# A change to a kernel

A Trainium2 kernel in raw Bass. Each change is traced through the code before it is run; then its result is given, and at the end why.

## The inputs

From the reference program:

~~~python
kernel_name = 'mk_vit_tower_cls_d1_tok_img768_r4_34ed23'
~~~

The reference program's inputs, by name, type and shape:

~~~text
x: float32 [16, 128, 128, 3]
cls_tok: float32 [1, 1, 192]
L0_tok_W: float32 [768, 192]
L0_tok_b: float32 [192]
L0_attn_Wq: float32 [12, 192, 16]
L0_attn_Wk: float32 [12, 192, 16]
L0_attn_Wv: float32 [12, 192, 16]
L0_attn_bq: float32 [12, 16]
L0_attn_bk: float32 [12, 16]
L0_attn_bv: float32 [12, 16]
L0_attn_Wo: float32 [192, 192]
L0_attn_bo: float32 [192]
L0_ffn_slot_params: float32 [192, 8, 4]
L0_ffn_scale: float32 []
L0_ffn_W_down: float32 [8, 192, 24]
L0_ffn_b_down: float32 [8, 24]
L0_ffn_W_up: float32 [8, 24, 192]
L0_ffn_b_up: float32 [8, 192]
~~~

## The kernel

This version passes the check below. Parts that the changes do not touch are left out, as marked.

~~~python
from contextlib import ExitStack
import concourse.bass as bass
from concourse import mybir
F32 = mybir.dt.float32
BF16 = mybir.dt.bfloat16
ALU = mybir.AluOpType
ACT = mybir.ActivationFunctionType
AX = mybir.AxisListType
B, NPATCH, D, PIX = 16, 64, 192, 768
HEADS, HD = 12, 16
TOK = NPATCH + 1
EXPERTS, SLOTS, HID = 8, 4, 24
NS = EXPERTS * SLOTS
PAIRS = B // 2
KC = 2
DC = D // KC
PC = PIX // 128
HC = HEADS // KC
HP = HEADS // 2
HPC = HP // KC
VW = 2 * HD + 2
QW = 32
NG = EXPERTS // 4
GROUPS = B // 4
EARLY_IMAGES = B - 4
ACT_HEADS = 3
SM_SCALE = HD ** -0.5
LN_EPS = 1e-5
L2_EPS = 1e-6
MASKED = -1e30
FIELDS_A = [("cls", D), ("btok", D), ("bq", KC), ("bk", KC), ("scale", 1)]
FIELDS_B = [("wq", KC * D), ("wk", KC * D), ("wv", KC * D)]
FIELDS_D = [("bo", D), ("bv", D)]
FIELDS_C = [("wo", KC * D), ("slots", KC * NS), ("wdown", KC * EXPERTS * QW), ("wup", NG * D), ("bdown", NG), ("bup", D)]
def width(fields):
    return sum(n for _, n in fields)
def offsets(fields):
    at, out = 0, {}
    for name, n in fields:
        out[name] = (at, n)
        at += n
    return out
def vit_tower_kernel(nc, xt, wtok, pack_a, pack_b, pack_d, pack_c, out_tok, out_cls):
    with ExitStack() as ctx:
        def sb(name, shape, dt=F32):
            return ctx.enter_context(nc.sbuf_tensor(name, shape, dt))
        def sem(name):
            return ctx.enter_context(nc.semaphore(name))
# ... lines 49 to 62 left out
        def field(name):
            for tile, fields in ((pa, FIELDS_A), (pb, FIELDS_B), (pc, FIELDS_C), (pd, FIELDS_D)):
                if name in offsets(fields):
                    a, n = offsets(fields)[name]
                    return tile[:, a:a + n]
# ... lines 68 to 117 left out
        disp = sb("disp", [64, 129])
        disp_t = sb("disp_t", [128, 64])
        disp_cls = sb("disp_cls", [64, 64])
        h_all = sb("h_all", [128, PAIRS, D])
# ... lines 122 to 148 left out
        bank = [ctx.enter_context(nc.psum_tensor(f"bank{i}", [128, 512], F32)) for i in (4, 5, 6, 7)]
        s_ps = ctx.enter_context(nc.psum_tensor("s_ps", [128, KC, 512], F32))
        pt_ps = ctx.enter_context(nc.psum_tensor("pt_ps", [128, 2, 512], F32))
        qx_ps, kl_ps, vm_ps, o_ps = bank
        cls_ps = pt_ps[:, 0, :]
        cls_end_ps = s_ps[:, 1, :]
# ... lines 155 to 165 left out
        (tok_done, ln1t_done, qk_done, v_done, s_done, pta_done, ptb_done, pv_done, ot_done, wo_done, xnt_done,
         ll_done, dc_done, xx_done) = (sem(n) for n in (
             "tok_done", "ln1t_done", "qk_done", "v_done", "s_done", "pta_done", "ptb_done", "pv_done", "ot_done",
             "wo_done", "xnt_done", "ll_done", "dc_done", "xx_done"))
        (h_ready, hbo_ready, ln1_step, ln1t_ready, q_ready, k_ready, km_act_ready, km_dve_ready, v_ready, smax_ready, ssub_ready,
         probs_ready, pta_ready, ptb_ready, pinv_ready, ctx_ready, ctxt_ready, h1_ready, ln2_step, xnt_ready,
         cmax_ready, cexp_ready, cinv_ready, comb_ready, dmax_ready, dexp_ready, dinv_ready, disp_ready,
         dcls_ready, dispt_ready, combt_ready, slots_ready) = (sem(n) for n in (
             "h_ready", "hbo_ready", "ln1_step", "ln1t_ready", "q_ready", "k_ready", "km_act_ready", "km_dve_ready",
             "v_ready",
             "smax_ready", "ssub_ready", "probs_ready", "pta_ready", "ptb_ready", "pinv_ready", "ctx_ready",
             "ctxt_ready", "h1_ready", "ln2_step", "xnt_ready", "cmax_ready", "cexp_ready", "cinv_ready",
             "comb_ready", "dmax_ready", "dexp_ready", "dinv_ready", "disp_ready", "dcls_ready", "dispt_ready",
             "combt_ready", "slots_ready"))
        passed = sem("passed")
        hid_done, hid_ready, ys_done, ys_ready, y_done, y_ready, yc_done, yc_ready, out_sp, out_act = (sem(n) for n in (
            "hid_done", "hid_ready", "ys_done", "ys_ready", "y_done", "y_ready", "yc_done", "yc_ready",
            "out_sp", "out_act"))
        SLOT_STEPS = 10
        WAIT_INPUTS, WAIT_NORM1, WAIT_COPY, WAIT_NORM2, WAIT_SOFTMAX, WAIT_ROUTING = (
            15, 8, 6, 13, 8, 20)
        IDENT, POWERS, HEAD_MASK, CAUSAL, CLS_HEADS, SLOT_MASK, CONSTANTS = 2, 5, 8, 12, 15, 18, 23
# ... lines 188 to 191 left out
        CLS = {name: i + 1 for i, name in enumerate(names)}
        def has(eng, s, n):
            if not isinstance(n, int) or n > 0:
                eng.wait_ge(s, n)
        def settled(eng):
            eng.sem_inc(passed, 1)
        def capped(n):
            return min(n, PAIRS) if isinstance(n, int) else n
        def all_slots(eng, run):
            def peeled(first, end):
                for t in range(first, end):
                    run(t, lambda k: 0 <= t + k < PAIRS)
            peeled(1, 2)
            with eng.Fori(2, PAIRS - 2) as t:
                run(t, lambda k: True)
            peeled(PAIRS - 2, PAIRS - 1)
        EARLY_CHUNKS = 4
        PC_PARTS = [slice(0, PC // 2), slice(PC // 2, PC)]
# ... lines 210 to 227 left out
        def _(pool):
            made = [0]
            def then(instruction):
                made[0] += 1
                instruction.then_inc(const_a, 1)
                pool.wait_ge(const_a, made[0])
            def keep(tile, compare, fill, base, pattern, channel):
                then(pool.affine_select(out=tile, in_=tile, compare_op=compare, fill=fill, base=base,
                                        pattern=pattern, channel_multiplier=channel))
# ... lines 237 to 252 left out
            def late_masks():
                then(pool.memset(slot_mask[:, :], 0.0))
                for b in range(2):
                    then(pool.memset(slot_mask[NS * b:NS * b + NS, 64 * (1 - b):64 * (1 - b) + 64], MASKED))
                then(pool.memset(cls_row_mask[:, :, :], 1.0))
                for b in range(4):
                    keep(cls_row_mask[NS * b:NS * b + NS], ALU.is_equal, 0.0, -b, [[-4, GROUPS], [1, B]], 0)
                assert made[0] == CONSTANTS
            def power(dst, src, exponents, step, n):
                pool.wait_ge(step, n)
                pool.tensor_tensor(dst, src, exponents, ALU.pow).then_inc(step, 1)
            def norm1_power(p):
                power(ln1_rstd[:, 1:2], ln1_rstd[:, 0:1], powers[:, 0:1], ln1_step, LN1_STEPS * p + 3)
            def residual(p):
                pool.wait_ge(h_ready, p + 1)
                pool.tensor_tensor(h_all[:, p, :], h_tok[:, :], b_o, ALU.add).then_inc(hbo_ready, 1)
            def norm2_powers(p):
                power(ln2_s[:, 2:4], ln2_s[:, 0:2], powers[:, 1:3], ln2_step, LN2_STEPS * p + 3)
            def cls_share(p):
                pool.wait_ge(disp_ready, p + 1)
                has(pool, xx_done, p)
                settled(pool)
                pool.tensor_scalar(disp_cls[:, :], ident[0:64, 0:64], disp[:, 128:129], None,
                                   ALU.mult).then_inc(dcls_ready, 1)
            def slot(t, there):
                norm2_powers(t - 1)
                if there(2):
                    norm1_power(t + 2)
                    residual(t + 2)
                cls_share(t - 1)
# ... lines 283 to 299 left out
        def _(pe):
            mm, tr = pe.matmul, pe.transpose
            def two_transposes(dst, src, rows):
                for kc in range(KC):
                    last = tr(dst[0:DC, kc * rows:(kc + 1) * rows], src[0:rows, kc * DC:(kc + 1) * DC],
                              ident[0:rows, 0:rows])
                return last
            def two_chunks(dst, lhs, rhs, first=True):
                for kc in range(KC):
                    last = mm(dst, lhs(kc), rhs(kc), start=first and kc == 0, stop=kc == KC - 1)
                return last
            def keep_clock(n, bank):
                for _ in range(n):
                    mm(bank[:, 0:2 * 128], idle[:, 0:128], idle[:, :], start=True, stop=True)
            def cls_part(result):
# ... lines 315 to 329 left out
                if result == "xn_turned":
                    pe.wait_ge(cls_step, CLS["xn"])
                    pe.wait_ge(q_ready, 2)
                    two_transposes(qx_ps, cls_xn, 64).then_inc(cls_step, 1)
                if result == "logits":
                    two_chunks(cls_end_ps[0:64, 0:NS], lambda k: cls_xn_t[:, k, :], lambda k: slot_dirs[:, k, 0, :])\
# ... lines 336 to 340 left out
            def queries_and_keys(p, early):
                if early:
                    pe.wait_ge(ln1t_ready, p + 1)
                    has(pe, combt_ready, p - 2)
                    has(pe, ctxt_ready, p - 1)
                for m in range(KC):
                    q_rhs = lambda k: ln1_t[:, k, :, 1:TOK]
                    k_rhs = lambda k: ln1_t[:, k, :, :]
                    two_chunks(qx_ps[0:DC, m * 128:(m + 1) * 128], lambda k: w_q[:, k, m * DC:(m + 1) * DC], q_rhs)
                    last = two_chunks(kl_ps[0:DC, m * 2 * TOK:(m + 1) * 2 * TOK],
                                      lambda k: w_k[:, k, m * DC:(m + 1) * DC], k_rhs)
                last.then_inc(qk_done, 1)
            def embedding(p, bank, first=False, chunks=range(PC)):
                if chunks.start == 0:
                    if not first:
                        pe.wait_ge(in_next, 16 * p)
                    has(pe, slots_ready, p - 3)
                    has(pe, v_ready, p - 1)
                x = xt_first if first else xt_next
                for c in chunks:
                    for i, part in enumerate(PC_PARTS):
                        if first and c == part.start:
                            pe.wait_ge(in_wt[i], 16)
                            pe.wait_ge(in_first[i], 16)
# ... lines 365 to 367 left out
            def values(p):
                has(pe, h_ready, capped(p + 2))
                two_chunks(vm_ps[0:64, 0:D], lambda k: ln1_t[:, k, 0, 1:TOK], lambda k: w_v[:, k, :])
                two_chunks(vm_ps[64:128, 0:D], lambda k: ln1_t[:, k, 1, 1:TOK], lambda k: w_v[:, k, :])\
                    .then_inc(v_done, 1)
            def scores(p, m, early):
                if m == 0:
                    if early and p == 0:
                        pe.wait_ge(const_a, CAUSAL)
                    pe.wait_ge(km_act_ready, p + 1)
# ... lines 378 to 387 left out
            def turn_probs(p):
                for m, turned in enumerate((pta_done, ptb_done)):
                    pe.wait_ge(probs_ready, KC * p + m + 1)
                    for i in range(HPC):
                        h = m * HC + 2 * i
                        last = tr(pt_ps[:, m, i * 128:(i + 1) * 128],
                                  probs[:, h:h + 2, :].rearrange("p h j -> p (h j)"), ident[:, :])
                    if m == KC - 1:
                        last = tr(pt_ps[0:HEADS, m, HPC * 128:(HPC + 1) * 128], probs_cls[:, :], ident[:, :])
                    last.then_inc(turned, 1)
            def context(p, early):
                pe.wait_ge(ptb_ready, p + 1)
                if early:
                    has(pe, h1_ready, p)
                    pe.wait_ge(v_ready, p + 1)
                if early and p == 0:
                    pe.wait_ge(cls_values, 1)
                mm(o_ps[:, 0:HP * VW], probs_cls_t[:, :], cls_v_heads[:, :, :].rearrange("h p w -> h (p w)"),
# ... lines 406 to 412 left out
            def turn_context(p, bank):
                pe.wait_ge(ctx_ready, p + 1)
                two_transposes(bank, ctx_n, 128).then_inc(ot_done, 1)
            def turn_norm1(p):
                pe.wait_ge(ln1_step, LN1_STEPS * (p + 1))
                has(pe, ctx_ready, p - 1)
                two_transposes(o_ps, ln1, 128).then_inc(ln1t_done, 1)
            def projection(p, early):
                has(pe, ln1t_ready, capped(p + 3))
                if early:
                    pe.wait_ge(ctxt_ready, p + 1)
                two_chunks(o_ps[:, 0:D], lambda k: ctx_t[:, k, :], lambda k: w_o[:, k, :]).then_inc(wo_done, 1)
            def turn_norm2(p, tokens, bank):
                pe.wait_ge(ln2_step, LN2_STEPS * (p + 1))
                has(pe, q_ready, capped(p + 3))
                two_transposes(bank, tokens, 128).then_inc(xnt_done, 1)
            def logits(p, early):
                pe.wait_ge(xnt_ready, p + 1)
                if early:
                    has(pe, k_ready, capped(p + 3))
                if early and p == 0:
                    pe.wait_ge(cls_xn_col, 1)
                    pe.wait_ge(const_a, SLOT_MASK)
                    pe.wait_ge(slot_step, SLOT_STEPS)
                two_chunks(kl_ps[:, 0:NS], lambda k: xn_t[:, k, 0:128], lambda k: slot_dirs[:, k, 0, :])
                mm(kl_ps[0:64, 64:64 + 129], ident_b[0:64, 0:64], slot_mask[:, :], start=True, stop=False)
                two_chunks(kl_ps[0:64, 64:64 + 129],
                           lambda k: slot_dirs[:, k, :, :].rearrange("p b s -> p (b s)"),
                           lambda k: xn_t[:, k, :], first=False).then_inc(ll_done, 1)
            def turn_weights(p):
                pe.wait_ge(disp_ready, p + 1)
                settled(pe)
                tr(qx_ps[:, 128:256], comb[:, :, :, :].rearrange("p c b s -> p (c b s)"), ident[:, :])
                tr(qx_ps[:, 0:64], disp[:, 0:128], ident[0:64, 0:64]).then_inc(dc_done, 1)
            def slot_inputs(p, tokens):
                pe.wait_ge(dispt_ready, p + 1)
                pe.wait_ge(dcls_ready, p + 1)
                has(pe, v_ready, capped(p + 3))
                for kc in range(KC):
                    mm(vm_ps[0:DC, kc * 64:(kc + 1) * 64], tokens[:, kc * DC:(kc + 1) * DC], disp_t[:, :],
                       start=True, stop=False)
                    last = mm(vm_ps[0:DC, kc * 64:(kc + 1) * 64], cls_xn[:, kc * DC:(kc + 1) * DC],
                              disp_cls[:, :], start=False, stop=True)
                last.then_inc(xx_done, 1)
            def slot(t, there):
                early = isinstance(t, int)
                if early and t == 1:
                    pe.wait_ge(cls_xn_col, 1)
                if there(1):
                    queries_and_keys(t + 1, early)
                if there(2):
                    embedding(t + 2, vm_ps)
                else:
                    pe.wait_ge(slots_ready, PAIRS - 3)
                    pe.wait_ge(v_ready, PAIRS - 1)
                    keep_clock(WAIT_NORM2, vm_ps)
                turn_norm2(t - 1, xn, qx_ps)
                turn_probs(t)
                logits(t - 1, early)
                context(t, early)
                values(t + 1)
                scores(t + 1, 0, early)
                turn_weights(t - 1)
                turn_context(t, kl_ps)
                if there(2):
                    turn_norm1(t + 2)
                scores(t + 1, 1, early)
                slot_inputs(t - 1, xn)
                projection(t, early)
            def hidden_units(images):
                for n in range(EXPERTS):
                    g, j = divmod(n, 4)
                    at = g * 64 + images.start * SLOTS
                    last = two_chunks(hid_ps[32 * j:32 * j + 32, at:at + len(images) * SLOTS],
                                      lambda k: w_down[:, k, n, :],
                                      lambda k: slots_t[:, k, images.start:images.stop, n * SLOTS:(n + 1) * SLOTS])
                last.then_inc(hid_done, 1)
            def slot_outputs(c):
                for g in range(NG):
                    if c == GROUPS - 1:
                        pe.wait_ge(hid_ready, EXPERTS + 4 * (g + 1))
                    last = mm(ys_bank[c][:, 0:D],
                              hidden[:, g, 4 * c:4 * c + 4, :, :].rearrange("p b e s -> p (b e s)"),
                              w_up[:, g, :], start=g == 0, stop=g == NG - 1)
                last.then_inc(ys_done, 1)
            def token_outputs(p):
                pe.wait_ge(combt_ready, p + 1)
                if p == 0:
                    pe.wait_ge(h1_ready, PAIRS)
                pe.wait_ge(ys_ready, max(p // 2 + 1, min(p + 1, len(y_bank))))
                has(pe, y_ready, p + 1 - len(y_bank))
                half = slice(64 * (p % 2), 64 * (p % 2) + 64)
                mm(y_bank[p % 3][:, 0:D], comb_t[half, p, :], y_slots[half, p // 2, :], start=True, stop=True)\
                    .then_inc(y_done, 1)
            def cls_outputs(c):
                pe.wait_ge(ys_ready, c + 1)
                last = mm(yc_ps[0:B, 0:D], cls_comb_t[:, c, :], y_slots[:, c, :], start=c == 0, stop=c == GROUPS - 1)
                if c == GROUPS - 1:
                    last.then_inc(yc_done, 1)
            pe.wait_ge(idle_ready, 1)
            keep_clock(WAIT_INPUTS, vm_ps)
            embedding(0, tok_first_ps, True)
            embedding(1, tok_second_ps)
            keep_clock(WAIT_NORM1, qx_ps)
            pe.wait_ge(const_a, IDENT)
            turn_norm1(0)
            cls_part("ln_turned")
            keep_clock(WAIT_COPY, qx_ps)
            pe.wait_ge(cls_step, CLS["ln_t"])
            pe.wait_ge(in_b, 16)
            queries_and_keys(0, True)
            turn_norm1(1)
            values(0)
            cls_part("v_ps")
            pe.wait_ge(q_ready, 1)
            pe.wait_ge(k_ready, 1)
            queries_and_keys(1, True)
            cls_part("v_turned")
            scores(0, 0, True)
            scores(0, 1, True)
            cls_part("wo_ps")
            embedding(2, vm_ps, chunks=range(0, EARLY_CHUNKS))
            pe.wait_ge(cls_bo, 1)
            turn_probs(0)
            embedding(2, vm_ps, chunks=range(EARLY_CHUNKS, PC))
            context(0, True)
            values(1)
            scores(1, 0, True)
            turn_context(0, kl_ps)
            cls_part("xn_turned")
            turn_norm1(2)
            scores(1, 1, True)
            projection(0, True)
            all_slots(pe, slot)
            pe.wait_ge(ssub_ready, KC * PAIRS)
            pe.wait_ge(slots_ready, EARLY_IMAGES // 2)
            hidden_units(range(0, EARLY_IMAGES))
            cls_part("logits")
            turn_probs(PAIRS - 1)
            pe.wait_ge(v_ready, PAIRS)
            keep_clock(WAIT_SOFTMAX, vm_ps)
            context(PAIRS - 1, True)
            turn_norm2(PAIRS - 2, xn, qx_ps)
            turn_context(PAIRS - 1, last_context_ps)
            logits(PAIRS - 2, True)
            cls_part("comb_turned")
            projection(PAIRS - 1, True)
            keep_clock(WAIT_ROUTING, vm_ps)
            turn_weights(PAIRS - 2)
            turn_norm2(PAIRS - 1, xn_last, last_norm2_ps)
            pe.wait_ge(cls_step, CLS["comb_t"])
            pe.wait_ge(hid_ready, EXPERTS)
            slot_outputs(0)
            logits(PAIRS - 1, True)
            slot_inputs(PAIRS - 2, xn)
            slot_outputs(1)
            slot_outputs(2)
            turn_weights(PAIRS - 1)
            token_outputs(0)
            keep_clock(WAIT_COPY, kl_ps)
            slot_inputs(PAIRS - 1, xn_last)
            token_outputs(1)
            keep_clock(WAIT_COPY, kl_ps)
            pe.wait_ge(slots_ready, PAIRS)
            hidden_units(range(EARLY_IMAGES, B))
            for p in range(2, EARLY_IMAGES // 2):
                token_outputs(p)
            cls_outputs(0)
            slot_outputs(GROUPS - 1)
            cls_outputs(1)
            cls_outputs(2)
            token_outputs(PAIRS - 2)
            token_outputs(PAIRS - 1)
            cls_outputs(GROUPS - 1)
        @block.vector
        def _(dve):
            dve.memset(table[:, :], 0.0)
            dve.memset(idle[:, :], 0.0).then_inc(idle_ready, 1)
            dve.memset(v_pairs[:, :, :, :], 0.0).then_inc(slot_step, 1)
            dve.memset(comb[:, :, :, :], 0.0).then_inc(slot_step, 1)
            dve.memset(hidden[:, :, :, :, :], 0.0).then_inc(hidden_zero, 1)
            dve.wait_ge(slot_step, 2)
            dve.memset(v_pairs[0:64, :, :, 2 * HD:2 * HD + 1], 1.0).then_inc(slot_step, 1)
            dve.memset(v_pairs[64:128, :, :, 2 * HD + 1:VW], 1.0).then_inc(slot_step, 1)
            def cls_statistics():
                dve.bn_stats(c_bn[:, :], cls_in[0:64]).then_inc(cls_step, 1)
                dve.wait_ge(cls_step, CLS["stats"])
                dve.bn_aggr(c_mv[:, :], c_bn[:, :]).then_inc(cls_step, 1)
                dve.wait_ge(cls_step, CLS["mean"])
                dve.tensor_scalar(c_rstd[:, 0:1], c_mv[:, 1:2], LN_EPS, None, ALU.add).then_inc(cls_step, 1)
            def cls_norm():
                dve.wait_ge(cls_step, CLS["rstd"])
                dve.tensor_scalar(cls_ln[:, :], cls_in[0:64], c_mv[:, 0:1], c_rstd[:, 1:2], ALU.subtract, ALU.mult)\
                   .then_inc(cls_step, 1)
            def cls_value():
                dve.wait_ge(in_d, 16)
                dve.wait_ge(cls_step, CLS["v_ps"])
                dve.tensor_tensor(cls_v[:, :], cls_ps[0:64, 0:D], b_v[0:64], ALU.add).then_inc(cls_step, 1)
                dve.wait_ge(cls_step, CLS["v"])
                dve.tensor_copy(cls_v_heads[:, :, 0:2 * HD], cls_v[0:HEADS].rearrange("h (p w) -> h p w", p=HP))\
                   .then_inc(cls_step, 1)
                dve.wait_ge(cls_step, CLS["v_heads"])
                dve.wait_ge(const_a, CLS_HEADS)
                dve.tensor_tensor(cls_v_heads[:, :, 0:2 * HD], cls_v_heads[:, :, 0:2 * HD],
                                  cls_head_mask[:, :, 0:2 * HD], ALU.mult)
                dve.tensor_copy(cls_v_heads[:, :, 2 * HD:VW], cls_head_mask[:, :, 2 * HD:VW])\
                   .then_inc(cls_values, 1)
            def norm2_variance(bn, mv, s, src, step, base):
                settled(dve)
                dve.bn_stats(bn[:, :], src).then_inc(step, 1)
                dve.wait_ge(step, base + 1)
                settled(dve)
                dve.bn_aggr(mv[:, :], bn[:, :]).then_inc(step, 1)
                dve.wait_ge(step, base + 2)
                dve.tensor_scalar(s[:, 0:1], mv[:, 1:2], LN_EPS, None, ALU.add)
                dve.tensor_scalar(s[:, 1:2], mv[:, 1:2], float(D), None, ALU.mult).then_inc(step, 1)
            def norm2_scaled(mv, s, src, dst, step, base):
                dve.wait_ge(step, base + 4)
                dve.tensor_scalar(s[:, 4:5], s[:, 2:3], L2_EPS, s[:, 3:4], ALU.mult, ALU.add).then_inc(step, 1)
                dve.wait_ge(step, base + 5)
                dve.reciprocal(s[:, 5:6], s[:, 4:5]).then_inc(step, 1)
                dve.wait_ge(step, base + 6)
                dve.tensor_scalar(dst, src, mv[:, 0:1], s[:, 5:6], ALU.subtract, ALU.mult).then_inc(step, 1)
            def cls_output():
                dve.wait_ge(cls_step, CLS["wo_ps"])
                dve.tensor_tensor(cls_h[:, :], cls_ps[0:64, 0:D], b_o[0:64], ALU.add).then_inc(cls_bo, 1)
                dve.wait_ge(cls_bo, 1)
                dve.tensor_tensor(cls_h[:, :], cls_h[:, :], cls_in[0:64], ALU.add).then_inc(cls_step, 1)
                dve.wait_ge(cls_step, CLS["h"])
                norm2_variance(c2_bn, c2_mv, c2_s, cls_h[:, :], cls_step, CLS["h"])
            def cls_norm2():
                norm2_scaled(c2_mv, c2_s, cls_h[:, :], cls_xn[:, :], cls_step, CLS["h"])
            def cls_largest_logit():
                dve.wait_ge(cls_step, CLS["logits"])
                dve.tensor_reduce(cc_max[:, :], cls_end_ps[0:64, 0:NS], AX.X, ALU.max, negate=True)\
                   .then_inc(cls_step, 1)
            def cls_weights():
                dve.wait_ge(cls_step, CLS["exp"])
                dve.reciprocal(cc_inv[:, :], cc_sum[:, :]).then_inc(cls_step, 1)
                dve.wait_ge(cls_step, CLS["inv"])
                dve.tensor_scalar(cc[:, :, :], cc_exp[:, :].unsqueeze(1).to_broadcast([64, 4, NS]), cc_inv[:, 0:1], None,
                                  ALU.mult).then_inc(cls_step, 1)
            def cls_rows():
                dve.wait_ge(cls_step, CLS["comb_turned"])
                dve.wait_ge(const_a, CONSTANTS)
                dve.tensor_scalar(cls_comb_t[:, :, :], cls_row_mask[:, :, :], cls_end_ps[:, 0:1], None, ALU.mult)\
                   .then_inc(cls_step, 1)
            def slot_squares():
                dve.wait_ge(in_c, 16)
                dve.tensor_tensor(slot_sq[:, :, :], slots_in, slots_in, ALU.mult).then_inc(slot_step, 1)
                dve.wait_ge(slot_step, 5)
                dve.tensor_reduce(slot_ss[:, :, :], slot_sq[:, :, :].rearrange("d k (n s) -> d k s n", s=SLOTS),
                                  AX.X, ALU.add).then_inc(slot_step, 1)
            def slot_directions():
                dve.wait_ge(slot_step, 7)
                dve.tensor_scalar(slot_ss[:, :, :], slot_ss[:, :, :], L2_EPS, None, ALU.add).then_inc(slot_step, 1)
                dve.wait_ge(slot_step, 8)
                dve.reciprocal(slot_inv[:, :, :], slot_ss[:, :, :]).then_inc(slot_step, 1)
                dve.wait_ge(slot_step, 9)
                dve.tensor_scalar(slot_inv[:, :, :], slot_inv[:, :, :], slot_scale[0:DC], None, ALU.mult)\
                   .then_inc(slot_inv_ready, 1)
                dve.wait_ge(slot_inv_ready, 1)
                for k in range(KC):
                    for b in range(2):
                        last = dve.tensor_tensor(
                            slot_dirs[:, k, b, :].rearrange("d (n s) -> d n s", s=SLOTS),
                            slots_in[:, k, :].rearrange("d (n s) -> d n s", s=SLOTS),
                            slot_inv[:, k, :].unsqueeze(1).to_broadcast([DC, EXPERTS, SLOTS]), ALU.mult)
                last.then_inc(slot_step, 1)
            def largest_scores(p):
                src = s_ps[:, :, 0:HC * TOK].rearrange("p m (h j) -> p m h j", j=TOK)
                for m in range(KC):
                    dve.wait_ge(s_done, KC * p + m + 1)
                    dve.tensor_reduce(s_max[:, m * HC:(m + 1) * HC], src[:, m], AX.X, ALU.max).then_inc(smax_ready, 1)
                for m in range(KC):
                    dve.wait_ge(smax_ready, KC * p + m + 1)
                    has(dve, probs_ready, KC * (p - 1) + m + 1)
                    dve.tensor_tensor(
                        s_sub[:, m * HC:(m + 1) * HC, :], src[:, m],
                        s_max[:, m * HC:(m + 1) * HC].unsqueeze(2).to_broadcast([128, HC, TOK]), ALU.subtract)\
                       .then_inc(ssub_ready, 1)
            def residual_and_variance(p):
                dve.wait_ge(wo_done, p + 1)
                dve.wait_ge(hbo_ready, p + 1)
                dve.tensor_tensor(h_all[:, p, :], o_ps[:, 0:D], h_all[:, p, :], ALU.add).then_inc(h1_ready, 1)
                dve.wait_ge(h1_ready, p + 1)
                norm2_variance(ln2_bn, ln2_mv, ln2_s, h_all[:, p, :], ln2_step, LN2_STEPS * p)
            def norm2(p, tokens):
                if tokens is xn:
                    has(dve, xx_done, p)
                norm2_scaled(ln2_mv, ln2_s, h_all[:, p, :], tokens[:, :], ln2_step, LN2_STEPS * p)
            def spread_keys(p, early):
                dve.wait_ge(k_ready, p + 1)
                has(dve, s_done, KC * p)
                if early and p == 0:
                    dve.wait_ge(const_a, HEAD_MASK)
                for h in range(ACT_HEADS, HC):
                    last = dve.tensor_scalar(k_heads[:, :, :, h, :],
                                             k_t[:, :, :].rearrange("d m (b j) -> d m b j", j=TOK),
                                             head_mask[:, h:h + 1], None, ALU.mult)
                last.then_inc(km_dve_ready, 1)
            def norm1_statistics(p, bank):
                dve.wait_ge(tok_done, p + 1)
                has(dve, hbo_ready, p)
                has(dve, ln1_step, LN1_STEPS * p)
                dve.tensor_tensor(h_tok[:, :], bank[:, 0:D], b_tok, ALU.add).then_inc(h_ready, 1)
                dve.wait_ge(h_ready, p + 1)
                dve.bn_stats(ln1_bn[:, :], h_tok[:, :]).then_inc(ln1_step, 1)
                dve.wait_ge(ln1_step, LN1_STEPS * p + 1)
                settled(dve)
                dve.bn_aggr(ln1_mv[:, :], ln1_bn[:, :]).then_inc(ln1_step, 1)
                dve.wait_ge(ln1_step, LN1_STEPS * p + 2)
                dve.tensor_scalar(ln1_rstd[:, 0:1], ln1_mv[:, 1:2], LN_EPS, None, ALU.add).then_inc(ln1_step, 1)
            def norm1(p):
                dve.wait_ge(ln1_step, LN1_STEPS * p + 4)
                has(dve, ln1t_done, p)
                dve.tensor_scalar(ln1[:, :], h_tok[:, :], ln1_mv[:, 0:1], ln1_rstd[:, 1:2],
                                  ALU.subtract, ALU.mult).then_inc(ln1_step, 1)
            def largest_logits(p):
                dve.wait_ge(ll_done, p + 1)
                has(dve, cexp_ready, p)
                has(dve, dexp_ready, p)
                dve.tensor_reduce(c_max[:, :], kl_ps[:, 0:NS], AX.X, ALU.max, negate=True).then_inc(cmax_ready, 1)
                dve.tensor_reduce(d_max[:, :], kl_ps[0:64, 64:64 + 129], AX.X, ALU.max, negate=True)\
                   .then_inc(dmax_ready, 1)
            def normalise_context(p):
                dve.wait_ge(pv_done, p + 1)
                o = o_ps[:, 0:HP * VW].rearrange("p (i w) -> p i w", w=VW)
                dve.reciprocal(p_inv[:, :].rearrange("p (i e) -> p i e", e=2), o[:, :, 2 * HD:VW])\
                   .then_inc(pinv_ready, 1)
                dve.wait_ge(pinv_ready, p + 1)
                has(dve, ot_done, p)
                dve.tensor_tensor(
                    ctx_n[:, :].rearrange("p (i e d) -> p i e d", e=2, d=HD),
                    o[:, :, 0:2 * HD].rearrange("p i (e d) -> p i e d", e=2),
                    p_inv[:, :].rearrange("p (i e) -> p i e", e=2).unsqueeze(3).to_broadcast([128, HP, 2, HD]),
                    ALU.mult).then_inc(ctx_ready, 1)
            def routing_weights(p):
                dve.wait_ge(cexp_ready, p + 1)
                dve.reciprocal(c_inv[:, :], c_sum[:, :]).then_inc(cinv_ready, 1)
                dve.wait_ge(dexp_ready, p + 1)
                dve.reciprocal(d_inv[:, :], d_sum[:, :]).then_inc(dinv_ready, 1)
                dve.wait_ge(cinv_ready, p + 1)
                has(dve, dc_done, p)
                has(dve, dcls_ready, p)
                for b in range(2):
                    rows = slice(64 * b, 64 * b + 64)
                    last = dve.tensor_scalar(comb[rows, :, b, :], c_exp[rows].unsqueeze(1).to_broadcast([64, 2, NS]),
                                             c_inv[rows, 0:1], None, ALU.mult)
                last.then_inc(comb_ready, 1)
                dve.wait_ge(dinv_ready, p + 1)
                dve.tensor_scalar(disp[:, :], d_exp[:, :], d_inv[:, 0:1], None, ALU.mult).then_inc(disp_ready, 1)
            def spread_values(p):
                dve.wait_ge(v_done, p + 1)
                has(dve, pv_done, p)
                for b in range(2):
                    rows = slice(64 * b, 64 * b + 64)
                    for e in range(2):
                        head = lambda x: x[rows].rearrange("p (i e d) -> p e i d", e=2, d=HD)[:, e]
                        last = dve.tensor_tensor(v_pairs[64 * e:64 * e + 64, b, :, HD * e:HD * e + HD],
                                                 head(vm_ps[:, 0:D]), head(b_v), ALU.add)
                last.then_inc(v_ready, 1)
            def slot(t, there):
                early = isinstance(t, int)
                largest_scores(t)
                residual_and_variance(t - 1)
                if early and t == 1:
                    slot_directions()
                norm2(t - 1, xn)
                spread_keys(t + 1, early)
                if there(2):
                    norm1_statistics(t + 2, vm_ps)
                largest_logits(t - 1)
                if there(2):
                    norm1(t + 2)
                routing_weights(t - 1)
                normalise_context(t)
                spread_values(t + 1)
            def slot_biases(c):
                dve.wait_ge(ys_done, c + 1)
                dve.tensor_tensor(y_slots[:, c, :], ys_bank[c][:, 0:D], b_up, ALU.add).then_inc(ys_ready, 1)
            def token_residual(p):
                dve.wait_ge(y_done, p + 1)
                dve.tensor_tensor(h_all[:, p, :], y_bank[p % 3][:, 0:D], h_all[:, p, :], ALU.add).then_inc(y_ready, 1)
            dve.wait_ge(in_a, 16)
            norm1_statistics(0, tok_first_ps)
            cls_statistics()
            norm1(0)
            cls_norm()
            norm1_statistics(1, tok_second_ps)
            norm1(1)
            cls_value()
            spread_keys(0, True)
            spread_values(0)
            slot_squares()
            largest_scores(0)
            cls_output()
            spread_keys(1, True)
            norm1_statistics(2, vm_ps)
            normalise_context(0)
            cls_norm2()
            norm1(2)
            spread_values(1)
            all_slots(dve, slot)
            largest_scores(PAIRS - 1)
            residual_and_variance(PAIRS - 2)
            norm2(PAIRS - 2, xn)
            cls_largest_logit()
            normalise_context(PAIRS - 1)
            cls_weights()
            largest_logits(PAIRS - 2)
            residual_and_variance(PAIRS - 1)
            routing_weights(PAIRS - 2)
            cls_rows()
            norm2(PAIRS - 1, xn_last)
            slot_biases(0)
            largest_logits(PAIRS - 1)
            routing_weights(PAIRS - 1)
            slot_biases(1)
            slot_biases(2)
            for p in range(EARLY_IMAGES // 2):
                token_residual(p)
            slot_biases(GROUPS - 1)
            for p in range(EARLY_IMAGES // 2, PAIRS):
                token_residual(p)
            dve.wait_ge(yc_done, 1)
            dve.tensor_tensor(cls_out[:, :], yc_ps[0:B, 0:D], cls_h[0:B, :], ALU.add).then_inc(yc_ready, 1)
        @block.scalar
        def _(act):
            for i, part in enumerate(PC_PARTS):
                act.dma_start(xt_first[:, part, :], xt[0, :, part, :]).then_inc(in_first[i], 16)
            act.dma_start(xt_next[:, :, :], xt[1]).then_inc(in_next, 16)
            act.dma_start(pd[:, :], pack_d).then_inc(in_d, 16)
            def load_table(function, into):
                act.wait_ge(idle_ready, 1)
                act.activation(table[:, into:into + 1], table[:, 0:1], function)
            def halves_of(ps, n):
                return ps[0:DC, 0:2 * n].rearrange("p (k r) -> p k r", k=KC)
            def exponentials(p):
                has(act, ptb_done, p)
                for m in range(KC):
                    heads = slice(m * HC, (m + 1) * HC)
                    act.wait_ge(ssub_ready, KC * p + m + 1)
                    last = act.activation(probs[:, heads, :], s_sub[:, heads, 1:TOK], ACT.Exp, scale=SM_SCALE)
                    if m == KC - 1:
                        last = act.activation(probs_cls[:, :], s_sub[:, :, 0], ACT.Exp, scale=SM_SCALE)
                    last.then_inc(probs_ready, 1)
            def queries(p):
                act.wait_ge(qk_done, p + 1)
                has(act, s_done, KC * p)
                for m in range(KC):
                    last = act.activation(q_t[:, m, :], qx_ps[0:DC, m * 128:(m + 1) * 128], ACT.Identity,
                                          bias=b_q[0:DC, m:m + 1])
                last.then_inc(q_ready, 1)
            def keys(p):
                has(act, km_dve_ready, p)
                for m in range(KC):
                    last = act.activation(k_t[:, m, :], kl_ps[0:DC, m * 2 * TOK:(m + 1) * 2 * TOK], ACT.Identity,
                                          bias=b_k[0:DC, m:m + 1])
                last.then_inc(k_ready, 1)
            def spread_keys(p, early):
                if early and p == 0:
                    act.wait_ge(const_a, HEAD_MASK)
                act.wait_ge(k_ready, p + 1)
                for h in range(ACT_HEADS):
                    last = act.activation(k_heads[:, :, :, h, :],
                                          k_t[:, :, :].rearrange("d m (b j) -> d m b j", j=TOK), ACT.Copy,
                                          scale=head_mask[:, h:h + 1])
                last.then_inc(km_act_ready, 1)
            def turned_norm2(p, bank):
                act.wait_ge(xnt_done, p + 1)
                has(act, ll_done, p)
                act.activation(xn_t[:, :, 0:128], halves_of(bank, 128), ACT.Copy).then_inc(xnt_ready, 1)
            def turned_probs(p):
                act.wait_ge(pta_done, p + 1)
                has(act, pv_done, p)
                turned = pt_ps[:, :, 0:HPC * 128].rearrange("p m (i q) -> p m i q", i=HPC)
                act.activation(probs_t[:, 0:HPC, :], turned[:, 0], ACT.Copy).then_inc(pta_ready, 1)
                act.wait_ge(ptb_done, p + 1)
                act.activation(probs_cls_t[:, :], pt_ps[0:HEADS, 1, HPC * 128:(HPC + 1) * 128], ACT.Copy)
                act.activation(probs_t[:, HPC:HP, :], turned[:, 1], ACT.Copy).then_inc(ptb_ready, 1)
            def routing(p):
                act.wait_ge(cmax_ready, p + 1)
                act.wait_ge(dmax_ready, p + 1)
                has(act, comb_ready, p)
                act.activation(c_exp[:, :], kl_ps[:, 0:NS], ACT.Exp, bias=c_max[:, 0:1],
                               accum_out=c_sum[:, 0:1]).then_inc(cexp_ready, 1)
                has(act, disp_ready, p)
                act.activation(d_exp[:, :], kl_ps[0:64, 64:64 + 129], ACT.Exp, bias=d_max[:, 0:1],
                               accum_out=d_sum[:, 0:1]).then_inc(dexp_ready, 1)
            def turned_weights(p):
                act.wait_ge(dc_done, p + 1)
                has(act, xx_done, p)
                act.activation(disp_t[:, :], qx_ps[:, 0:64], ACT.Copy).then_inc(dispt_ready, 1)
                act.activation(comb_t[:, p, :], qx_ps[:, 128:256], ACT.Copy).then_inc(combt_ready, 1)
            def turned_context(p, bank):
                act.wait_ge(ot_done, p + 1)
                has(act, wo_done, p)
                act.activation(ctx_t[:, :, :], halves_of(bank, 128), ACT.Copy).then_inc(ctxt_ready, 1)
            def turned_norm1(p):
                act.wait_ge(ln1t_done, p + 1)
                has(act, v_done, p)
                for k in range(KC):
                    last = act.activation(ln1_t[:, k, :, 1:TOK],
                                          o_ps[0:DC, k * 128:(k + 1) * 128].rearrange("p (b r) -> p b r", b=2),
                                          ACT.Copy)
                last.then_inc(ln1t_ready, 1)
            def slot_inputs(p):
                act.wait_ge(xx_done, p + 1)
                act.activation(slots_t[:, :, bass.ds(2 * p, 2), :].rearrange("d k b s -> d k (b s)"),
                               halves_of(vm_ps, 64), ACT.Copy).then_inc(slots_ready, 1)
            def slot(t, there):
                exponentials(t)
                queries(t + 1)
                keys(t + 1)
                spread_keys(t + 1, False)
                turned_norm2(t - 1, qx_ps)
                turned_probs(t)
                routing(t - 1)
                turned_weights(t - 1)
                turned_context(t, kl_ps)
                if there(2):
                    turned_norm1(t + 2)
                slot_inputs(t - 1)
            def hidden_units(images):
                for n in range(EXPERTS):
                    g, j = divmod(n, 4)
                    rows = slice(32 * j, 32 * j + 32)
                    at = g * 64 + images.start * SLOTS
                    act.activation(hidden[rows, g, images.start:images.stop, n, :],
                                   hid_ps[rows, at:at + len(images) * SLOTS].rearrange("p (b s) -> p b s", s=SLOTS),
                                   ACT.Gelu, bias=b_down[rows, g:g + 1]).then_inc(hid_ready, 1)
            turned_norm1(0)
            act.wait_ge(cls_step, CLS["ln_turned"])
            act.activation(ln1_t[:, :, :, 0], halves_of(cls_ps, 64)[:, :, 0:2], ACT.Copy)
            act.activation(cls_ln_t[:, :, :], halves_of(cls_ps, 64), ACT.Copy).then_inc(cls_step, 1)
            queries(0)
            keys(0)
            turned_norm1(1)
            spread_keys(0, True)
            act.wait_ge(cls_step, CLS["v_turned"])
            act.activation(cls_v_t[:, :, :], halves_of(cls_ps, 64), ACT.Copy).then_inc(cls_step, 1)
            queries(1)
            keys(1)
            exponentials(0)
            turned_probs(0)
            spread_keys(1, True)
            turned_context(0, kl_ps)
            act.wait_ge(cls_step, CLS["xn_turned"])
            act.activation(cls_xn_t[:, :, :], halves_of(qx_ps, 64), ACT.Copy).then_inc(cls_step, 1)
            act.activation(xn_t[:, :, 128:129], halves_of(qx_ps, 64)[:, :, 0:1], ACT.Copy).then_inc(cls_xn_col, 1)
            turned_norm1(2)
            all_slots(act, slot)
            exponentials(PAIRS - 1)
            turned_probs(PAIRS - 1)
            turned_norm2(PAIRS - 2, qx_ps)
            act.wait_ge(cls_step, CLS["max"])
            act.activation(cc_exp[:, :], cls_end_ps[0:64, 0:NS], ACT.Exp, bias=cc_max[:, 0:1],
                           accum_out=cc_sum[:, 0:1]).then_inc(cls_step, 1)
            turned_context(PAIRS - 1, last_context_ps)
            routing(PAIRS - 2)
            act.wait_ge(hid_done, 1)
            act.wait_ge(hidden_zero, 1)
            hidden_units(range(0, EARLY_IMAGES))
            turned_norm2(PAIRS - 1, last_norm2_ps)
            turned_weights(PAIRS - 2)
            load_table(ACT.Exp, 1)
            routing(PAIRS - 1)
            slot_inputs(PAIRS - 2)
            load_table(ACT.Gelu, 2)
            turned_weights(PAIRS - 1)
            slot_inputs(PAIRS - 1)
            act.wait_ge(hid_done, 2)
            hidden_units(range(EARLY_IMAGES, B))
            act.wait_ge(y_ready, PAIRS - 1)
            act.dma_start(out_tok[:, PAIRS - 2, :], h_all[:, PAIRS - 2, :]).then_inc(out_act, 16)
            act.wait_ge(out_act, 16)
def _packed(np, fields, arrays, rows):
    got = np.zeros((rows, width(fields)), np.float32)
    at = 0
    for name, n in fields:
        a = arrays[name]
        got[:a.shape[0], at:at + n] = a.reshape(a.shape[0], n)
        at += n
    return got
def kernel(**inputs):
    import numpy as np
    import concourse.bacc as bacc
    from concourse.bass_utils import run_bass_kernel_spmd
    a = {k.removeprefix("L0_"): np.asarray(v) for k, v in inputs.items()}
    side = 8
    x = a["x"].reshape(PAIRS, 2, side, 16, side, 16, 3).transpose(0, 3, 5, 6, 1, 2, 4)
    x = x.reshape(PAIRS, PC, 128, 128).transpose(0, 2, 1, 3)
    wt = a["tok_W"].reshape(PC, 128, D).transpose(1, 0, 2)
    def rows(v, n=128):
        return np.broadcast_to(v.reshape(1, -1), (n, v.size))
    def chunks(w):
        return w.reshape(KC, DC, -1).transpose(1, 0, 2)
    def heads(w):
        return chunks(w.transpose(1, 0, 2).reshape(D, D))
    wdown = np.zeros((DC, KC, EXPERTS, QW), np.float32)
    wdown[:, :, :, :HID] = chunks(a["ffn_W_down"].transpose(1, 0, 2)).reshape(DC, KC, EXPERTS, HID)
    wup = np.zeros((4, QW, NG, D), np.float32)
    wup[:, :HID] = a["ffn_W_up"].reshape(NG, 4, HID, D).transpose(1, 2, 0, 3)
# ... lines 1017 to 1031 left out
    for name, v in (("xt", x), ("wtok", wt), ("pack_a", pack_a), ("pack_b", pack_b), ("pack_d", pack_d), ("pack_c", pack_c)):
        arrays[name] = np.ascontiguousarray(v)
        args.append(nc.dram_tensor(name, arrays[name].shape, F32, kind="ExternalInput").ap())
    args.append(nc.dram_tensor("out_tok", (128, PAIRS, D), F32, kind="ExternalOutput").ap())
    args.append(nc.dram_tensor("out_cls", (B, D), F32, kind="ExternalOutput").ap())
# ... lines 1037 to 1043 left out
~~~

## The check

Each version is built for the chip and then run in the instruction-level simulator with its race detector on. The run must end, and the outputs must be finite and agree with the reference within bounds. A version can fail by a data race, a semaphore race, a deadlock, NaN or inf, wrong values, a read of memory that it has not written, or a refusal by the build. The simulator fills memory that was never written with NaN and refuses most reads of bytes that still belong to an earlier tile.

## Change 1, to the kernel above

~~~diff
--- before.py
+++ after.py
@@ -569,17 +569,16 @@
             slot_outputs(2)
             turn_weights(PAIRS - 1)
             token_outputs(0)
-            keep_clock(WAIT_COPY, kl_ps)
+            token_outputs(1)
             slot_inputs(PAIRS - 1, xn_last)
-            token_outputs(1)
-            keep_clock(WAIT_COPY, kl_ps)
+            token_outputs(2)
+            cls_outputs(0)
             pe.wait_ge(slots_ready, PAIRS)
             hidden_units(range(EARLY_IMAGES, B))
-            for p in range(2, EARLY_IMAGES // 2):
+            for p in range(3, EARLY_IMAGES // 2):
                 token_outputs(p)
-            cls_outputs(0)
+            cls_outputs(1)
             slot_outputs(GROUPS - 1)
-            cls_outputs(1)
             cls_outputs(2)
             token_outputs(PAIRS - 2)
             token_outputs(PAIRS - 1)
@@ -830,6 +829,9 @@
             routing_weights(PAIRS - 1)
             slot_biases(1)
             slot_biases(2)
+            dve.wait_ge(dc_done, PAIRS)
+            dve.wait_ge(xx_done, PAIRS - 1)
+            dve.tensor_copy(disp_t[:, :], qx_ps[:, 0:64]).then_inc(dispt_ready, 1)
             for p in range(EARLY_IMAGES // 2):
                 token_residual(p)
             slot_biases(GROUPS - 1)
@@ -903,7 +905,10 @@
             def turned_weights(p):
                 act.wait_ge(dc_done, p + 1)
                 has(act, xx_done, p)
-                act.activation(disp_t[:, :], qx_ps[:, 0:64], ACT.Copy).then_inc(dispt_ready, 1)
+                if isinstance(p, int) and p == PAIRS - 1:
+                    act.wait_ge(dispt_ready, PAIRS)
+                else:
+                    act.activation(disp_t[:, :], qx_ps[:, 0:64], ACT.Copy).then_inc(dispt_ready, 1)
                 act.activation(comb_t[:, p, :], qx_ps[:, 128:256], ACT.Copy).then_inc(combt_ready, 1)
             def turned_context(p, bank):
                 act.wait_ge(ot_done, p + 1)
~~~

### Trace

1. The hunks, in order.
 - PE tail: both `keep_clock(WAIT_COPY, kl_ps)` calls go. `token_outputs(1)` moves ahead of `slot_inputs(PAIRS - 1, xn_last)`. `token_outputs(2)` and `cls_outputs(0)` move ahead of `pe.wait_ge(slots_ready, PAIRS)`. The loop starts at 3, and `cls_outputs(1)` moves ahead of `slot_outputs(GROUPS - 1)`. Touched, among others: y_bank[1], y_bank[2], yc_ps, vm_ps, y_done, ys_ready, dispt_ready.
 - DVE tail: after `slot_biases(2)` come waits on dc_done 8 and xx_done 7, then a copy of `qx_ps[:, 0:64]` into `disp_t` that increments dispt_ready.
 - ACT `turned_weights`: for p = 7 the disp_t copy becomes a wait for dispt_ready 8. The comb_t copy stays.

2. Operands. PAIRS = 8, EARLY_IMAGES = 12, GROUPS = 4. The copy reads [128, 64] F32 from PSUM and writes [128, 64] F32 to SBUF on VectorE. The Trainium skill's PSUM page allows VectorE reads of PSUM, and there is one PSUM input. This closes as legal.

3. Does dispt_ready still count correctly? ACT calls `turned_weights` with p = 0 in the first peeled slot, p = 1 to 4 in the Fori, p = 5 in the last peeled slot, then 6 and 7. Only the integer 7 takes the new branch, so ACT makes 7 increments and DVE makes the eighth. The DVE increment needs xx_done 7, which comes from PE `slot_inputs(6)`, and that waits `dispt_ready, p + 1` = 7. The eighth increment is therefore after the seventh, and no wait can be met by a mixture.

4. Is disp_t safe? Its last reader before the copy is PE `slot_inputs(6)`. Its end is `last.then_inc(xx_done, 1)`, value 7, which `dve.wait_ge(xx_done, PAIRS - 1)` awaits. The data in qx_ps are from `turn_weights(7)`, which makes dc_done 8. The next reader, PE `slot_inputs(7)`, waits dispt_ready 8. disp_t closes.

5. Do DVE and ACT meet in the qx_ps bank? The Trainium skill's PSUM page says two engines on one bank and quadrant collide even read against read. ACT reads `qx_ps[:, 128:256]` only after `act.wait_ge(dispt_ready, PAIRS)`, which the DVE copy increments on completion. For p = 6, ACT's reads precede ACT `routing(7)`, whose cexp_ready 8 leads to DVE disp_ready 8, which `turn_weights(7)` awaits. This closes.

6. Is there a wait cycle? DVE waits dc_done 8. PE reaches `turn_weights(7)` after `slot_outputs(1)` and `slot_outputs(2)`, which wait for nothing, and after disp_ready 8, which DVE gave in `routing_weights(7)` before `slot_biases(1)`. PE `token_outputs(0)` needs ys_ready 1, combt_ready 1 and h1_ready 8. `token_outputs(1)` needs ys_ready max(1, 2) = 2 and y_ready -1, which is skipped. DVE meets ys_ready 2 and 3 before its new waits. Then `slot_inputs(7)` needs dispt_ready 8 from DVE, which no longer depends on later PE work. `token_outputs(2)` needs ys_ready 3 and y_ready 0, skipped. `token_outputs(3)` needs y_ready 1, from DVE `token_residual(0)`, right after the copy. ACT waits dispt_ready 8, then goes on to `slot_inputs(7)`, giving slots_ready 8. No cycle appears.

7. `cls_outputs(0)` reads cls_comb_t, written by DVE `cls_rows()` before `slot_biases(0)`. Its wait on ys_ready 1 covers that. `cls_outputs(1)` waits ys_ready 2. The order c = 0, 1, 2, 3 is kept for the start and stop flags. Where yc_ps, y_bank and hid_ps lie is in left-out lines, so whether the earlier position overlaps another bank's user is not settled here.

8. Next, the waits lost along with the removed producer. dispt_ready 8 used to be incremented by ACT in `turned_weights(7)`. ACT's tail order is `routing(PAIRS - 1)`, `slot_inputs(PAIRS - 2)`, the Gelu load, `turned_weights(PAIRS - 1)`. The Trainium skill's PSUM page states that ScalarE's queue is strict FIFO. So the old increment came after ACT `slot_inputs(6)`, which reads `halves_of(vm_ps, 64)`, that is vm_ps[0:96, 0:128]. PE `slot_inputs(7)` writes exactly `vm_ps[0:DC, kc * 64:(kc + 1) * 64]` for kc = 0, 1, the same 96 partitions and 128 columns, with start=True. Does anything still order that write after that read?

9. The waits in PE `slot_inputs(7)` one by one:
 - `dispt_ready, 8`: now from DVE. DVE's last evidence about ACT is cexp_ready 8 and dexp_ready 8 from `routing(7)`, which comes before ACT `slot_inputs(6)`. Its new waits, dc_done and xx_done, are PE's own increments.
 - `dcls_ready, 8`: Pool `cls_share` waits disp_ready 8 and xx_done 7. Neither follows ACT's read.
 - `has(pe, v_ready, capped(10))` = 8: from DVE `spread_values(7)` in the last peeled slot, far earlier.

10. PE's preceding waits: `token_outputs(0)` and `token_outputs(1)` ask combt_ready 1 and 2, h1_ready 8 and ys_ready 1 and 2. `turn_weights(7)` asks disp_ready 8. `slot_outputs(1)` and `slot_outputs(2)` ask nothing. The only later wait on slots_ready is `pe.wait_ge(slots_ready, PAIRS)`, after the write. The earlier one is `slots_ready, EARLY_IMAGES // 2` = 6, which covers ACT `slot_inputs(5)` and not `slot_inputs(6)`, whose value is 7.

11. So the ACT read making slots_ready 7 and the PE write making xx_done 8 have a common ancestor, xx_done 7, but no edge between them. The DVE path from dc_done 8 to the copy can finish while ACT is still in `routing(7)`'s successor, `slot_inputs(6)`. This is a write after read on vm_ps and also two engines in the same bank and quadrants. The Trainium skill calls PE write against ScalarE read there a collision. No left-out part lies between these instructions: both `slot_inputs` bodies and both tails are printed.

12. Finite wrong values or a timeout would need more than this. Values may even be right in simulated time, because ACT usually finishes first, yet the missing edge is there on every schedule for a detector that looks at ordering.

13. Weighing. The deadlock, count, disp_t and qx_ps questions closed. The one that stays open is vm_ps: ACT's read for pair 6 against PE's `slot_inputs(7)`, formerly ordered only through ACT's dispt_ready 8. Possible overlaps of the hoisted token and class outputs are secondary and would be of the same kind. The forecast is a data race on vm_ps.

Verdict before the run: it fails with a data race (chance of passing: 8 in 100).

### Result

The version failed with a data race.

~~~text
PsumBankConflict: PSUM bank conflict (core 0): PE WRITE(bank6) and the earlier Activation READ(bank6) both use PSUM bank 2, partitions 0-31, and nothing orders them: the earlier instruction is Activation instruction #192 and engine PE is only synchronized with Activation instructions through #191.
Prior Instruction I-1672 : ACT Activation wait:S[xx_done]>=7 out=[dt.float32@slots_t_set+384:[[1024, 96], [512, 2], [1, 64]]] in=[dt.float32@bank6_set:[[512, 96], [1, 128]], 0, 1, 0] func=ActivationFunctionType.Copy  update:S[slots_ready]++1
Current Instruction I-826 :  PE Matmult wait:S[v_ready]>=8 out=[dt.float32@bank6_set:[[512, 96], [1, 64]]] in=[dt.float32@disp_t_set:[[64, 128], [1, 64]], dt.float32@xn_last_set:[[192, 128], [1, 96]]] start_tensor_calc=True stop_tensor_calc=False tile_size=(128, 128) tile_position=(0, 0) 
~~~

## Trying a fix

Steps 8 to 11 found this fault. Activation #192, I-1672 (xx_done 7, slots_ready update), is `slot_inputs(6)` reading bank6, that is `vm_ps`; PE I-826 is the first matmul of `slot_inputs(7)`, ordered only through #191. PE must await slots_ready 7 before that write.

~~~diff
--- before.py
+++ after.py
@@ -571,4 +571,5 @@
             token_outputs(0)
             token_outputs(1)
+            pe.wait_ge(slots_ready, PAIRS - 1)
             slot_inputs(PAIRS - 1, xn_last)
             token_outputs(2)
~~~

Activation's seventh slots_ready increment completes its bank6 read and needs only xx_done 7, issued earlier by PE, so the wait adds no cycle. The eighth increment needs xx_done 8, which follows the wait. The VectorE copy stays. The remaining risk is the hoisted `cls_outputs(0)` and `token_outputs(2)`: their bank assignments are left out, and a shared bank could show a second conflict. Token banks are likely guarded by ys_ready; `yc_ps` is less certain. Chance of passing: 77 in 100.

The patched version passed the check.

The run confirms that the added wait orders the pair and that no second fault shows; the patched version was not run on a chip. It cures the fault, and the whole change stays. By the code, `dve.wait_ge(slots_ready, PAIRS - 1)` before the new copy would serve too, since PE awaits the copy's increment; that form was not run. "needs only xx_done 7" is too narrow: `routing(PAIRS - 1)` comes first in ACT's order. Its maxima follow PE's `logits(PAIRS - 1, True)`, which PE issues before the new wait, so there is still no cycle. The forecast's `yc_ps` and token banks were guesses at left-out lines.

## Why change 1 failed

The deciding rule is that accesses by two engines to one PSUM bank and quadrant need an order between them. The Trainium skill's PSUM page gives it: a TensorE write against a ScalarE read there raises `PSUM_COLLISION`, and the reader mostly gets wrong data. Before the change, ACT's own eighth `dispt_ready` increment protected these lines. A chip would be harmed whenever the two overlap, and also when the write comes wholly first, since ACT would then read the new data; how often either happens was not measured.

The trace in hindsight. The forecast was right. Steps 8 to 11 decided it. Step 10 has one slip: "The earlier one is `slots_ready, EARLY_IMAGES // 2` = 6". PE has other earlier waits on it, `has(pe, slots_ready, p - 3)` and `pe.wait_ge(slots_ready, PAIRS - 3)` = 5. The highest value in any of PE's earlier waits on it is still 6, so the finding stands. Step 12's "ACT usually finishes first" is a guess that no run shows. Its "Finite wrong values or a timeout would need more than this" is wrong for the values: the missing order is enough for them once the read and the write overlap or change places. Step 7 left the places of `yc_ps`, `y_bank` and `hid_ps` open, their lines being left out. The patched version keeps all the moved outputs and passed, so the check has no complaint there; the chip is not settled by that.

To carry over. When a semaphore's increment moves from one engine to another, list what the old engine had finished before that increment, here a PSUM read of the bank that the waiter overwrites, and, for each item that a waiter's later accesses rely on, find another wait that covers it.
